# A change to a kernel

A Trainium2 kernel in raw Bass. Each change is traced through the code before it is run; then its result is given, and at the end why.

## The inputs

From the reference program:

~~~python
kernel_name = 'mk_macaron_d1_jaxref_r4_38c966'
~~~

The reference program's inputs, by name, type and shape:

~~~text
L0_attn_x: float32 [4, 512, 512]
L0_attn_w_in: float32 [2560, 512]
L0_attn_w_out: float32 [512, 512]
L0_ffn_switch_w: float32 [8, 262144]
L0_ffn_switch_b: float32 [8]
L0_ffn_w1: float32 [8, 32, 32]
L0_ffn_b1: float32 [8, 32]
L0_ffn_w2: float32 [8, 32, 32]
L0_ffn_b2: float32 [8, 32]
L0_ffn_w3: float32 [512, 512]
L0_ffn_b3: float32 [512]
~~~

## The kernel

This version passes the check below. Parts that the changes do not touch are left out, as marked.

~~~python
from contextlib import ExitStack
import concourse.bass as bass
from concourse import mybir
P = 128
ALU = mybir.AluOpType
ACT = mybir.ActivationFunctionType
AX = mybir.AxisListType
F32 = mybir.dt.float32
F32R = mybir.dt.float32r
BF16 = mybir.dt.bfloat16
B, S, D = 4, 512, 512
NT = S // P
KC = D // P
E, TOPK = 8, 2
HD = 32
HPC = P // HD
CHUNK = 64
ROLES = 4
GUARD = 1e-6
LN_EPS = 1e-5
RMS_EPS = 1.1920928955078125e-07
A_MIN, A_MAX = 0.6, 0.9995
LEAST = 1.2e-38
FB = HD + 1
RT = 4
RC = HD // RT
TABLES = D + 2 * FB * E + 2 * E
PAIR = 2
HALF = PAIR * HD
WIN_PARTS = 1 + KC
PART = KC * D
JOB_A, JOB_V, JOB_K, JOB_G = range(ROLES)
OUT_JOBS = ROLES * KC
IN_JOBS = NT + OUT_JOBS
HEADS = D // HD
H_JOBS = TOPK * KC
HID = 2
class Steps:
    def __init__(self, eng, sem):
        self.eng, self.sem, self.base, self.n = eng, sem, 0, 0
    def mark(self, ins):
        self.n += 1
        ins.then_inc(self.sem, 1)
        return self.base + self.n
    def wait(self, value):
        self.eng.wait_ge(self.sem, value)
    def do(self, ins):
        self.wait(self.mark(ins))
def macaron_kernel(nc, x, w_in, w_out, switch_w, tables_in, w3, out):
    x2_dram = nc.dram_tensor("x2_dram", (B, S, D), F32).ap()
    with ExitStack() as ctx:
        def sb(name, shape, dt=F32, into=ctx):
            return into.enter_context(nc.sbuf_tensor(name, shape, dt))
        def sem(name):
            return ctx.enter_context(nc.semaphore(name))
# ... lines 56 to 97 left out
            prod = sb("prod", [P, TOPK, FB, E], into=region)
            w_diag = sb("w_diag", [P, TOPK, PAIR, HD], into=region)
# ... lines 100 to 110 left out
        xt_hi = sb("xt_hi", [P, KC, S], F32R)
        xt_lo = sb("xt_lo", [P, KC, S], F32R)
# ... lines 113 to 153 left out
        pair_of = sb("pair_of", [P, PAIR])
# ... lines 155 to 171 left out
        lg = sb("lg", [P, B, E])
        probs = sb("probs", [P, B, E])
        eq = sb("eq", [P, B, E])
        ahead = sb("ahead", [P, E, E])
        half_of = sb("half_of", [P, 1])
        red = sb("red", [P, B])
        fence = sb("fence", [P, 1])
        place = sb("place", [P, B, E])
# ... lines 180 to 183 left out
        def weights(of):
            return dict(sel=of[0:2], w1_hi=of[2], w1_lo=of[3], w2_hi=of[4], w2_lo=of[5])
# ... lines 186 to 194 left out
        def is_late(f):
            return isinstance(f, int) and f >= B
        def ffn_set(f):
            return (late1 if f % 2 else late0) if is_late(f) else ffn0
        def ffn_input(f):
            if isinstance(f, int) and f > B:
                return ((xa1, s_xa1, 16), (x1p, s_xa2, 16), (xa, s_xa, 16 * (B + 1)))[f - B - 1]
            if isinstance(f, int) and f == 0:
                return xa, s_x0, NT - 1
            return xa, s_xa, 16 * f
        def late_copy(b, t):
            return t >= NT - 2 and not is_first(b)
        def is_first(f):
            return isinstance(f, int) and f == 0
        def hid_set(f, c):
            if c % 2 == 0:
                return hid0
            return hid1 if is_first(f) or is_late(f) else hid_row
        banks = [ctx.enter_context(nc.psum_tensor(f"bank{i}", [P, 512], F32)) for i in range(8)]
# ... lines 214 to 229 left out
        SW_PARTS = [1, 1, 4, 4]
# ... lines 231 to 250 left out
        s_rn = sem("s_rn")
        s_rs2 = sem("s_rs2")
        s_rna = sem("s_rna")
        s_rm = sem("s_rm")
        s_mix = sem("s_mix")
        s_lg = sem("s_lg")
        s_sh = sem("s_sh")
        s_exp = sem("s_exp")
        s_sel = [sem("s_sel1"), sem("s_sel2")]
        s_b1 = sem("s_b1")
        s_xn = sem("s_xn")
        s_xb = sem("s_xb")
        s_t1 = sem("s_t1")
        s_t1e = sem("s_t1e")
        s_xtl = sem("s_xtl")
        s_h = sem("s_h")
        s_gelu = sem("s_gelu")
        s_hh = sem("s_hh")
        s_hl = sem("s_hl")
# ... lines 270 to 294 left out
        FIRST = ["O0", "O1", "O2", "O3", "W0", "W1", "W2", "W3"]
        ROW = ["A0", "A1", "O0", "O1", "O2", "A2", "O3", "W0", "W1", "W2", "W3", "A3"]
        ROW_OUT = ["A0", "A1", "A2", "W0", "W1", "W2", "W3", "A3"]
# ... lines 298 to 300 left out
        def out_bank(name):
            return x_bank[int(name[1])] if name[0] == "O" else o_bank[int(name[1]) % 2]
        def row_bank(name):
            return x_bank[int(name[1])] if name[0] == "O" else o_bank[ROW_OUT.index(name) % 2]
        last_bank = o_bank + t_bank
        def job_first(name):
            return FIRST.index(name)
        def job_row(b, name):
            return b * len(ROW) + (row_base + ROW.index(name))
        def job_last(name):
            return last_base + int(name[1])
        def b2_of(f):
            if isinstance(f, int):
                return b2_col[:, f % B:f % B + 1]
            return b2_row[:]
        def job_ffn(f, name):
            if is_late(f):
                return job_late(f, name)
            return job_first(name) if isinstance(f, int) and f == 0 else job_row(f - 1, name)
        def job_late(f, name):
            n, r = int(name[1]), f - B
            if name[0] == "O":
                return late_base + (n if r == 0 else KC + 8 * (r - 1) + 2 * n + 1)
            return late_base + KC + (8 * r + 2 * n if r < B - 1 else 8 * (B - 1) + n)
        EVENTS = [(0, t, 0, B) for t in range(NT)]
        EVENTS += [(1, t, 0, B - 1) for t in range(NT)]
        EVENTS += [(1, t, B - 1, B) for t in range(NT)]
        FEW, LAST = NT, 2 * NT
        xn_of = [[xnw, xnr, xnw, xnr], [xnw, xnr, xn_h, xn_z]]
        def normed(n):
            _, t, lo, hi = EVENTS[n]
            if n < FEW + 2:
                return n + 1
            assert n >= LAST
            return n - 1
        LATE_PIECES = []
        for i in range(WIN_PARTS):
            LATE_PIECES.append((NT + ROLES * i, [(8 * i, 8 * i + 8), (40 + 4 * i, 44 + 4 * i)]))
        def mm3(pe, res, a_hi, a_lo, b_hi, b_lo, start, stop, onto=False):
            pe.matmul(res, a_hi, b_hi, start=start, stop=False, skip_group_check=onto)
            pe.matmul(res, a_hi, b_lo, start=False, stop=False, skip_group_check=onto)
            return pe.matmul(res, a_lo, b_hi, start=False, stop=stop, skip_group_check=onto)
# ... lines 343 to 345 left out
            def row_of(src, f):
                return src[f].rearrange("(t p) d -> p t d", p=P)
            def chunk_load(src, t, rows):
                dst = xa if t % 2 == 0 else x1p
                sp.dma_start(dst[:, 0:rows], src[0:rows, t * P:(t + 1) * P, :].rearrange("b p d -> p b d")
                             ).then_inc(s_xr[t % 2], 16)
            def first_load(t):
                sp.dma_start(first_chunk[t][:], x[:, t * P:(t + 1) * P, :].rearrange("b p d -> p b d")
                             ).then_inc(s_xc[t], 16)
            def weight_load(t):
                n = E * D // SW_PARTS[t]
                src = switch_w[:, t].rearrange("p d e c -> p (d e c)")
                dst = route_w[:, t].rearrange("p d e c -> p (d e c)")
                for i in range(SW_PARTS[t]):
                    sp.dma_start(dst[:, i * n:(i + 1) * n], src[:, i * n:(i + 1) * n]).then_inc(s_sw[t][i], 16)
# ... lines 361 to 376 left out
            def store_x2(b, t, src, job):
                sp.wait_ge(s_obf, job + 1)
                sp.dma_start(x2_dram[b, t * P:(t + 1) * P, :], src[:, t, :]).then_inc(s_x2, 16)
# ... lines 380 to 388 left out
            def late_weights(i):
                jobs, spans = LATE_PIECES[i]
                sp.wait_ge(s_in, IN_JOBS * (B - 1) + jobs)
                for g in spans:
                    late_piece(*g)
            def late_piece(lo, hi):
                cols = slice(lo * E * HD, hi * E * HD)
                sp.dma_start(route_w[:].rearrange("p t d e c -> p (t d e c)")[:, cols],
                             switch_w.rearrange("p t d e c -> p (t d e c)")[:, cols]).then_inc(s_swl, 16)
# ... lines 398 to 427 left out
        def _(pe):
# ... lines 429 to 452 left out
            def logits(phase):
                if phase == 1:
                    pe.wait_ge(s_obf, last_base + 2)
                pe.wait_ge(s_mix, phase + 1)
                pe.matmul(o_bank[1][:, 0:B * E], ones[:], lmix[:].rearrange("p b e -> p (b e)"),
                          start=True, stop=True).then_inc(s_lg, 1)
            def t1(f, c, after_row, after_ffn):
                if c == 0:
                    pe.wait_ge(s_xn, NT * (f + 1))
                if after_ffn:
                    pe.wait_ge(s_obf, job_late(f - 1, f"O{c}") + 1)
# ... lines 464 to 473 left out
                    else:
                        rows = xn_0 if isinstance(f, int) and f == B else xnw
                        src = rows[:, t * D + c * P:t * D + (c + 1) * P]
                    tp = pe.matmul(x_bank[c][:, t * P:(t + 1) * P], src, ident[:], is_transpose=True,
                                   start=(t == 0), stop=(t == NT - 1))
                tp.then_inc(s_t1, 1)
            def hidden(f, c, after_row):
                use = ffn_set(f)
                if c == 0:
                    pe.wait_ge(s_sel[0], f + 1)
                pe.wait_ge(s_t1e, KC * f + c + 1)
                pe.wait_ge(s_xtl, KC * f + c + 1)
                for k in range(PAIR):
                    if after_row is not None and c == 0:
                        pe.wait_ge(s_ina, OUT_JOBS * after_row + 15 + k)
                    elif not (isinstance(f, int) and f == 0 and c == 0):
                        pe.wait_ge(s_gelu, H_JOBS * f + PAIR * (c - 1) + k + 1)
                half = [slice(k * HALF, (k + 1) * HALF) for k in range(PAIR)]
                dst = [h_bank[k][:] for k in range(PAIR)]
                for k in range(PAIR):
                    pe.matmul(dst[k], use["w1_hi"][half[k], :], use["xt_hi"][half[k], c, :], start=True, stop=False)
                for k in range(PAIR):
                    pe.matmul(dst[k], use["w1_lo"][half[k], :], use["xt_hi"][half[k], c, :], start=False, stop=False)
                for k in range(PAIR):
                    pe.matmul(dst[k], use["w1_hi"][half[k], :], use["xt_lo"][half[k], c, :], start=False,
                              stop=True).then_inc(s_h, 1)
            def experts_out(f, c):
                use = ffn_set(f)
                if c == 0:
                    pe.wait_ge(s_sel[1], f + 1)
                _, hi, lo = hid_set(f, c)
                for k in range(PAIR):
                    pe.wait_ge(s_hl, H_JOBS * f + PAIR * c + k + 1)
                    out_cols = slice(HALF, 3 * HALF) if k == 0 else slice(0, 2 * HALF)
                    mm = mm3(pe, x_bank[c][:], use["w2_hi"][:].rearrange("p j c -> p (j c)")[:, out_cols],
                             use["w2_lo"][:].rearrange("p j c -> p (j c)")[:, out_cols], hi[:, k, :],
                             lo[:, k, :], False, k == PAIR - 1, True)
                mm.then_inc(s_ob, 1)
            def project(t, bank, a_hi, a_lo, w_hi, w_lo, chunks=range(KC), chunk_wait=lambda k: None):
                tok = slice(t * P, (t + 1) * P)
                for k in chunks:
                    chunk_wait(k)
                    mm = mm3(pe, bank[:], a_hi[:, k, tok], a_lo[:, k, tok], w_hi[:, k, :], w_lo[:, k, :],
                             k == 0, k == KC - 1)
                if chunks[-1] == KC - 1:
                    mm.then_inc(s_ob, 1)
            def w3_tile(f, t, bank, free):
                use = ffn_set(f)
                def z_ready(k):
                    if t == 0:
                        pe.wait_ge(s_obf, job_ffn(f, f"O{k}") + 1)
                if free is not None:
                    pe.wait_ge(s_obf, free + 1)
                project(t, bank, use["z_hi"], use["z_lo"], w3_hi, w3_lo, chunk_wait=z_ready)
            def w3_ahead():
                pe.wait_ge(s_w3h, 1)
                pe.wait_ge(s_w3l, 1)
                bank = out_bank("W0")
                for k in range(KC - 1):
                    pe.wait_ge(s_zh, k + 1)
                    pe.matmul(bank[:], z_hi[:, k, 0:P], w3_hi[:, k, :], start=(k == 0), stop=False)
                    pe.matmul(bank[:], z_hi[:, k, 0:P], w3_lo[:, k, :], start=False, stop=False)
            def w3_behind():
                bank = out_bank("W0")
                for k in range(KC - 1):
                    pe.wait_ge(s_obf, job_first(f"O{k}") + 1)
                    pe.matmul(bank[:], z_lo[:, k, 0:P], w3_hi[:, k, :], start=False, stop=False)
                k = KC - 1
                pe.wait_ge(s_zh, KC)
                pe.matmul(bank[:], z_hi[:, k, 0:P], w3_hi[:, k, :], start=False, stop=False)
                pe.matmul(bank[:], z_hi[:, k, 0:P], w3_lo[:, k, :], start=False, stop=False)
                pe.wait_ge(s_obf, job_first(f"O{k}") + 1)
                pe.matmul(bank[:], z_lo[:, k, 0:P], w3_hi[:, k, :], start=False, stop=True).then_inc(s_ob, 1)
            def w3_late(f, t):
                free = job_late(f, f"W{t - 2}") if t >= 2 else job_late(f - 1, f"W{t + 2}") if f > B else None
                w3_tile(f, t, out_bank(f"W{t}"), free)
            def out_tile(b, t, bank, chunks=range(KC)):
                if t == 0:
                    pe.wait_ge(s_yh, KC * b + chunks[-1] + 1)
                    pe.wait_ge(s_yl, KC * b + chunks[-1] + 1)
                project(t, bank, y_hi, y_lo, wo_hi, wo_lo, chunks)
            def t2(b, t):
                if t == 0:
                    pe.wait_ge(s_gelu, H_JOBS * (b + 1))
                pe.wait_ge(s_xn1, NT * b + t + 1)
                for c in range(KC):
                    tp = pe.transpose(in_bank[t][:, c * P:(c + 1) * P],
                                      xnw[:, t * D + c * P:t * D + (c + 1) * P], ident[:])
                tp.then_inc(s_t2, 1)
# ... lines 563 to 578 left out
            def q_back(b, c):
                pe.wait_ge(s_qn, NT * (b + 1))
                if c >= 2:
                    pe.wait_ge(s_qm, KC * b + c - 1)
                for t in range(NT):
                    mm = pe.transpose(t_bank[c % 2][:, t * P:(t + 1) * P], qn[:, t, c * P:(c + 1) * P], ident[:])
                mm.then_inc(s_qt, 1)
# ... lines 586 to 611 left out
                def do(name, chunks=range(KC)):
                    n, bank = int(name[1]), row_bank(name)
                    if name[0] == "O":
                        experts_out(f, n)
                        return
                    i = ROW_OUT.index(name)
                    free = job_row(b, ROW_OUT[i - 2]) if i >= 2 else job_row(b, ROW[0]) - 1
                    if name[0] == "W":
                        w3_tile(f, n, bank, free)
                    else:
                        if chunks[0] == 0:
                            pe.wait_ge(s_obf, free + 1)
                        if isinstance(b, int) and b == 0 and name == "A0":
                            pe.wait_ge(s_woh, 1)
                            pe.wait_ge(s_wol, 1)
                        out_tile(b, n, bank, chunks)
# ... lines 628 to 704 left out
                        hidden(f + 1, c - 2, None)
            for t in range(NT):
                w3_late(2 * B - 1, t)
        @block.scalar
        def _(act):
            def load_table(func):
                act.activation(table_out[:], two[:], func)
            def route_exp(phase):
                act.wait_ge(s_sh, phase + 1)
                act.activation(probs[:], lg[:], ACT.Exp).then_inc(s_exp, 1)
            def t1_out(f, c):
                use = ffn_set(f)
                act.wait_ge(s_t1, KC * f + c + 1)
                act.activation(use["xt_hi"][:, c, :], x_bank[c][:], ACT.Copy).then_inc(s_t1e, 1)
            def gelu(f, c):
                if c == 0:
                    act.wait_ge(s_b1, f + 1)
                for k in range(TOPK):
                    act.wait_ge(s_h, H_JOBS * f + TOPK * c + k + 1)
                    if not (is_first(f) and c < 2):
                        act.wait_ge(s_hl, H_JOBS * f + TOPK * (c - HID) + k + 1)
                    act.activation(hid_set(f, c)[0][:, k, :], h_bank[k][:], ACT.Gelu,
                                   bias=ffn_set(f)["sel"][1][:, HD:FB]).then_inc(s_gelu, 1)
            def hidden_hi(f, c, read_job):
                src, hi, _ = hid_set(f, c)
                if read_job is not None:
                    act.wait_ge(s_ob, read_job + 1)
                for k in range(TOPK):
                    act.wait_ge(s_gelu, H_JOBS * f + TOPK * c + k + 1)
                    act.activation(hi[:, k, :], src[:, k, :], ACT.Copy).then_inc(s_hh, 1)
            def second_hi(f, c):
                src, hi, _ = hid_set(f, c)
                if c == 0:
                    act.wait_ge(s_sel[1], f + 1)
                elif c >= HID:
                    act.wait_ge(s_ob, job_ffn(f, f"O{c - HID}") + 1)
                act.wait_ge(s_gelu, H_JOBS * f + TOPK * c + TOPK)
                act.activation(hi[:, 1, :], src[:, 1, :], ACT.Copy).then_inc(s_hh, 1)
            def z_out(f, c):
                act.wait_ge(s_ob, job_ffn(f, f"O{c}") + 1)
                use = ffn_set(f)
                act.activation(use["z_hi"][:, c, :], x_bank[c][:], ACT.Identity,
                               bias=b2_of(f)).then_inc(s_zh, 1)
            def ffn(f, begun):
# ... lines 749 to 758 left out
                for c in range(KC):
                    z_out(f, c)
                    if c < 2:
                        gelu(f, c + 2)
                        second_hi(f, c + 2)
            def t2_out(b, between=lambda t: None):
                for t in range(NT):
                    act.wait_ge(s_t2, NT * b + t + 1)
# ... lines 767 to 779 left out
            def y_out(b, c):
                act.wait_ge(s_y, KC * b + c + 1)
                act.activation(y_hi[:, c, :], yt[:], ACT.Copy).then_inc(s_yh, 1)
            def group(b, c, after_a=lambda c: None):
                def bank(r):
                    act.wait_ge(s_in, IN_JOBS * b + NT + ROLES * c + r + 1)
                    return in_bank[(r + 2) % 4][:]
# ... lines 787 to 797 left out
            def q_square(b, t):
                act.wait_ge(s_in, IN_JOBS * b + t + 1)
                if t >= 2:
                    act.wait_ge(s_qr, NT * b + t - 1)
                act.activation(q_sq[t % 2][:], q_bank[t][:], ACT.Square).then_inc(s_sq, 1)
            def attention(b, between=lambda c: None):
                for t in range(NT):
                    q_square(b, t)
                for c in range(KC):
                    group(b, c)
                    between(c)
            def row_ffn(b):
                def begun():
                    y_out(b, KC - 1)
                ffn(b + 1, begun)
                t2_out(b + 1)
                load_table(ACT.Sigmoid)
            def split_in(g):
                act.wait_ge(s_raw[g], 16)
                act.activation(part_hi[g], raw[g], ACT.Copy).then_inc(s_whi, 1)
# ... lines 818 to 850 left out
            def next_row():
                act.wait_ge(s_rs2, NT)
                act.wait_ge(s_xa, 16)
                for t in range(NT):
                    act.activation(xnw[:, t * D:(t + 1) * D], xa[:, t, :], ACT.Identity,
                                   scale=rstd[:, 1, t:t + 1], bias=shift[:, 1, t:t + 1]).then_inc(s_xn, 1)
            def weights(c):
                if c == 0:
                    split_in(4)
                if c == 1:
                    next_row()
                    act.wait_ge(s_wor, 16)
                    act.activation(wo_hi[:], wo_raw[:], ACT.Copy).then_inc(s_woh, 1)
# ... lines 864 to 870 left out
            def route_norm(t):
                act.wait_ge(s_rs2, FEW + t + 1)
                for b in range(B - 1):
                    dst = xn_of[1][t][:].rearrange("p (d b c) -> p d b c", b=B, c=RC)[:, :, b, :]
                    src = (xa if t % 2 == 0 else x1p)[:, b, :].rearrange("p (d c) -> p d c", c=RC)
                    ins = act.activation(dst, src, ACT.Identity, scale=rstd[:, b, t:t + 1], bias=shift[:, b, t:t + 1])
                ins.then_inc(s_rna, 1)
            def row_norm(f, row, dst):
                src, *loaded = ffn_input(f)
                if f == B:
                    act.wait_ge(s_yl, KC * B)
                else:
                    act.wait_ge(s_rm, 2 * NT)
                act.wait_ge(*loaded)
                for t in range(NT):
                    act.activation(dst[:, t * D:(t + 1) * D], src[:, t, :], ACT.Identity,
                                   scale=rstd[:, row, t:t + 1], bias=shift[:, row, t:t + 1]).then_inc(s_xn, 1)
# ... lines 888 to 913 left out
        def _(pool):
            own = Steps(pool, s_po)
            for ap, value in ((ident, 0.0), (diag, 0.0), (heads, 0.0), (row_part, 1.0), (neg_half, -0.5), (two, 2.0), (ones, 1.0),
                              (ahead, 0.0), (half_of, 1.0)):
                own.mark(pool.memset(ap[:], value))
            own.wait(own.n)
            own.mark(pool.affine_select(out=ident_r[:], in_=ident[:], compare_op=ALU.not_equal, fill=1.0, base=0,
                                        pattern=[[-1, P]], channel_multiplier=1))
# ... lines 922 to 941 left out
            own.mark(pool.memset(set0[5][:].bitcast(F32), 0.0))
            own.wait(own.n)
            pool.tensor_tensor(pair_of[:], head_of[:, 0:PAIR], head_of[:, PAIR:HPC], ALU.add).then_inc(s_pc, 1)
            def route_rstd(n):
                _, t, lo, hi = EVENTS[n]
                pool.wait_ge(s_rv, n + 1)
                pool.tensor_tensor(rstd[:, lo:hi, t], mv[:, lo:hi, t, 1], neg_half[:, 0:hi - lo],
                                   ALU.pow).then_inc(s_rp, 1)
                if FEW <= n < LAST:
                    row_shift(n)
            def row_shift(n):
                _, t, lo, hi = EVENTS[n]
                pool.wait_ge(s_rp, n + 1)
                pool.tensor_tensor(shift[:, lo:hi, t], neg_mu[:, lo:hi, t], rstd[:, lo:hi, t],
                                   ALU.mult).then_inc(s_rs2, 1)
            def residual_bias(f, t):
                ap = ffn_input(f)[0][:, t, :]
                pool.wait_ge(s_xn, NT * f + t + 1)
                pool.tensor_tensor(ap, ap, b3_half, ALU.add).then_inc(s_xb, 1)
            def ln_rstd(b):
                for t in range(NT):
                    pool.wait_ge(s_v1, NT * b + t + 1)
                    pool.tensor_tensor(rstd1[:, t:t + 1], mv1[:, t, 1:2], neg_half[:, 0:1],
                                       ALU.pow).then_inc(s_p1, 1)
            def q_rstd(b, t):
                pool.wait_ge(s_ms, NT * b + t + 1)
                pool.tensor_tensor(rs[:, t, :], ms[:, t, :], neg_half[:], ALU.pow).then_inc(s_rs, 1)
            for t in range(NT):
                route_rstd(t)
            for t in range(NT):
                row_shift(t)
            pool.wait_ge(s_b3, 1)
            pool.wait_ge(s_x0, NT - 1)
            pool.wait_ge(s_rn, normed(NT - 1))
            for t in range(NT):
                residual_bias(0, t)
            ln_rstd(0)
            with pool.Fori(0, B - 1) as b:
                for t in range(NT):
                    q_rstd(b, t)
                ln_rstd(b + 1)
            for t in range(NT):
                q_rstd(B - 1, t)
            for c in range(KC):
                route_rstd(FEW + c)
            for n in range(LAST, len(EVENTS)):
                route_rstd(n)
            pool.wait_ge(s_obf, late_base)
            pool.memset(set1[4][:].bitcast(F32), 0.0).then_inc(s_pad, 1)
            pool.memset(set1[5][:].bitcast(F32), 0.0).then_inc(s_pad, 1)
            pool.wait_ge(s_xtl, KC * (B + 1))
            for c in range(KC):
                residual_bias(B, c)
            for f in range(B + 1, 2 * B):
                for c in range(KC):
                    if c in (1, 2) and f + 1 < 2 * B:
                        pool.wait_ge(s_sel[c - 1], f + 2)
                    else:
                        pool.wait_ge(s_obf, job_late(f - 1, f"W{c}") + 1)
                    residual_bias(f, c)
        @block.vector
        def _(ve):
            own = Steps(ve, s_ve)
            def route_src(n):
                phase, t, lo, hi = EVENTS[n]
                slot = first_chunk[t] if phase == 0 else (xa if t % 2 == 0 else x1p)
                return lambda b: x1[:, t, :] if lo > 0 else slot[:, b, :]
            def route_stats(n):
                phase, t, lo, hi = EVENTS[n]
                src = route_src(n)
                if lo == 0:
                    if phase == 0:
                        ve.wait_ge(s_xc[t], 16)
                    else:
                        ve.wait_ge(s_xr[t % 2], 16 * (t // 2 + 1))
                for b in range(lo, hi):
                    m = own.mark(ve.bn_stats(stats[:, b, :], src(b)))
                return m
            def route_var(n, m):
                phase, t, lo, hi = EVENTS[n]
                own.wait(m)
                for b in range(lo, hi):
                    m = own.mark(ve.bn_aggr(mv[:, b, t, :], stats[:, b, :]))
                own.wait(m)
                if n < LAST:
                    ve.tensor_scalar(neg_mu[:, lo:hi, t], mv[:, lo:hi, t, 0], -1.0, None, ALU.mult)
                ve.tensor_scalar(mv[:, lo:hi, t, 1], mv[:, lo:hi, t, 1], LN_EPS, None, ALU.add).then_inc(s_rv, 1)
            def route_norm(n):
                phase, t, lo, hi = EVENTS[n]
                src = route_src(n)
                ve.wait_ge(s_rp, n + 1)
                if phase == 0:
                    ve.tensor_scalar(x1[:, t, :], first_chunk[t][:, 0, :], mv[:, 0, t, 0:1], rstd[:, 0, t:t + 1],
                                     ALU.subtract, ALU.mult).then_inc(s_xn, 1)
                    if t >= 2:
                        ve.wait_ge(s_rm, t - 1)
# ... lines 1038 to 1042 left out
            def choose(phase):
                def over_e(ap):
                    return ap.unsqueeze(2).to_broadcast([P, B, E])
                ve.wait_ge(s_rm, NT * (phase + 1))
                acc = o_bank[0][:, 0:E * RC].rearrange("p (e c) -> p e c", e=E)
                scratch = prod[:].rearrange("p k f e -> p (k f e)")[:, 0:E * RC].rearrange("p (e c) -> p e c", e=E)
                own.do(ve.tensor_tensor(scratch, acc, diag[:].unsqueeze(1).to_broadcast([P, E, RC]), ALU.mult))
                own.do(ve.tensor_reduce(part[:], scratch, AX.X, ALU.add))
                ve.tensor_tensor(lmix[:], part[:].unsqueeze(1).to_broadcast([P, B, E]), over_e(row_of[:]),
                                 ALU.mult).then_inc(s_mix, 1)
                ve.wait_ge(s_lg, phase + 1)
                own.do(ve.tensor_tensor(lg[:], o_bank[1][:, 0:B * E].rearrange("p (b e) -> p b e", b=B),
                                        sw_bias.unsqueeze(1).to_broadcast([P, B, E]), ALU.add))
                pairs = prod[:].rearrange("p k f e -> p (k f e)")[:, 0:B * E * E].rearrange(
                    "p (b j i) -> p b j i", b=B, j=E)
                top = own.mark(ve.tensor_reduce(red[:], lg[:], AX.X, ALU.max))
                own.do(ve.tensor_tensor(pairs, lg[:].unsqueeze(2).to_broadcast([P, B, E, E]),
                                        lg[:].unsqueeze(3).to_broadcast([P, B, E, E]), ALU.subtract))
                n = own.mark(ve.tensor_tensor(pairs, pairs, ahead[:].unsqueeze(1).to_broadcast([P, B, E, E]),
                                              ALU.is_ge))
                own.wait(top)
                ve.tensor_tensor(lg[:], lg[:], over_e(red[:]), ALU.subtract).then_inc(s_sh, 1)
                own.wait(n)
                own.do(ve.tensor_reduce(place[:], pairs, AX.X, ALU.add))
            def gate(phase):
                ve.wait_ge(s_exp, phase + 1)
                own.do(ve.tensor_reduce(red[:], probs[:], AX.X, ALU.add))
                own.do(ve.reciprocal(red[:], red[:]))
                own.do(ve.tensor_tensor(probs[:], probs[:], red[:].unsqueeze(2).to_broadcast([P, B, E]), ALU.mult))
                m = own.mark(ve.scalar_tensor_tensor(out=pick_g[:], in0=place[:], scalar=half_of[:], in1=probs[:],
                                                     op0=ALU.is_equal, op1=ALU.mult))
                n = own.mark(ve.scalar_tensor_tensor(out=eq[:], in0=place[:], scalar=float(TOPK), in1=probs[:],
                                                     op0=ALU.is_lt, op1=ALU.mult))
                own.wait(m)
                m = own.mark(ve.tensor_reduce(gate_p[:], pick_g[:], AX.X, ALU.add))
                own.wait(n)
                own.do(ve.tensor_tensor(eq[:], eq[:], b2_tab.unsqueeze(1).to_broadcast([P, B, E]), ALU.mult))
                own.do(ve.tensor_reduce(b2_col[:], eq[:], AX.X, ALU.add))
                own.wait(m)
            def select(row, f, n, gates=lambda: None):
                use = ffn_set(f)
                w_diag = use["w_diag"]
                if n == 0:
                    prod, out = use["prod"][:, :, 0:HD, :], use["sel"][0]
                    for k in range(TOPK):
                        m = own.mark(ve.scalar_tensor_tensor(
                            out=prod[:, k], in0=place[:, bass.ds(row, 1), :].to_broadcast([P, HD, E]),
                            scalar=float(k), in1=tab[0][:, 0:HD, :], op0=ALU.is_equal, op1=ALU.mult))
                    own.wait(m)
                    for k in range(TOPK):
                        m = own.mark(ve.tensor_reduce(out[:, k, :], prod[:, k], AX.X, ALU.add))
                    own.wait(m)
                    for k in range(TOPK):
                        m = own.mark(ve.tensor_tensor(
                            w_diag[:, k], out[:, k, :].unsqueeze(1).to_broadcast([P, PAIR, HD]),
                            pair_of[:].unsqueeze(2).to_broadcast([P, PAIR, HD]), ALU.mult))
                    own.wait(m)
                    full = w_diag[:].rearrange("p k j c -> p (k j c)")
                    hi, lo = use["w1_hi"][:], use["w1_lo"][:]
                else:
                    prod, out = use["prod"][:, 0], use["sel"][1]
                    own.do(ve.scalar_tensor_tensor(
                        out=prod, in0=place[:, bass.ds(row, 1), :].to_broadcast([P, FB, E]), scalar=half_of[:],
                        in1=tab[1], op0=ALU.is_equal, op1=ALU.mult))
                    ve.tensor_reduce(out[:], prod, AX.X, ALU.add).then_inc(s_b1, 1)
                    gates()
                    ve.wait_ge(s_b1, f + 1)
                    own.do(ve.scalar_tensor_tensor(
                        out=w_diag[:, 0], in0=out[:, 0:HD].unsqueeze(1).to_broadcast([P, PAIR, HD]),
                        scalar=gate_p[:, bass.ds(row, 1)], in1=pair_of[:].unsqueeze(2).to_broadcast([P, PAIR, HD]),
                        op0=ALU.mult, op1=ALU.mult))
                    if is_late(f):
                        ve.wait_ge(s_pad, 2)
                    full = w_diag[:, 0].rearrange("p j c -> p (j c)")
                    hi, lo = use["w2_hi"][:, 1, :], use["w2_lo"][:, 1, :]
                    if not isinstance(f, int):
                        own.mark(ve.tensor_copy(b2_row[:], b2_col[:, bass.ds(row, 1)]))
                own.do(ve.tensor_copy(hi, full))
                ve.tensor_tensor(lo, full, hi, ALU.subtract).then_inc(s_sel[n], 1)
                ve.wait_ge(s_sel[n], f + 1)
            def normalise(f, row):
                src, *loaded = ffn_input(f)
                ve.wait_ge(*loaded)
                for t in range(NT):
                    ve.tensor_scalar(xnw[:, t * D:(t + 1) * D], src[:, t, :], mv[:, bass.ds(row, 1), t, 0],
                                     rstd[:, bass.ds(row, 1), t], ALU.subtract, ALU.mult).then_inc(s_xn, 1)
            def residual_bias(f):
                ve.wait_ge(s_b3, 1)
                for t in range(NT):
                    ap = ffn_input(f)[0][:, t, :]
                    ve.tensor_tensor(ap, ap, b3_half, ALU.add).then_inc(s_xb, 1)
            def split_hidden(f, c, read_job):
                src, hi, lo = hid_set(f, c)
                for k in range(TOPK):
                    ve.wait_ge(s_gelu, H_JOBS * f + TOPK * c + k + 1)
                    if k == 0 and read_job is not None:
                        ve.wait_ge(s_ob, read_job + 1)
                    if k == 1:
                        ve.wait_ge(s_hh, KC * f + c + 1)
                    else:
                        own.do(ve.tensor_copy(hi[:, k, :], src[:, k, :]))
                    ve.tensor_tensor(lo[:, k, :], src[:, k, :], hi[:, k, :], ALU.subtract).then_inc(s_hl, 1)
            def hidden_lo(f, c):
                src, hi, lo = hid_set(f, c)
                for k in range(TOPK):
                    ve.wait_ge(s_hh, H_JOBS * (f - B) + TOPK * c + KC * B + k + 1)
                    ve.tensor_tensor(lo[:, k, :], src[:, k, :], hi[:, k, :], ALU.subtract).then_inc(s_hl, 1)
            def xt_split(f, c):
                ve.wait_ge(s_t1e, KC * f + c + 1)
                use = ffn_set(f)
                ve.tensor_tensor(use["xt_lo"][:, c, :], x_bank[c][:], use["xt_hi"][:, c, :],
                                 ALU.subtract).then_inc(s_xtl, 1)
            def z_split(f, c, bank):
                use = ffn_set(f)
                ve.wait_ge(s_zh, KC * f + c + 1)
                ve.scalar_tensor_tensor(out=use["z_lo"][:, c, :], in0=bank[:], scalar=b2_of(f),
                                        in1=use["z_hi"][:, c, :], op0=ALU.add, op1=ALU.subtract).then_inc(s_obf, 1)
            def w3_add(f, t, job, bank):
                ve.wait_ge(s_xb, NT * f + t + 1)
                ve.wait_ge(s_ob, job + 1)
                ve.tensor_tensor(x1[:, t, :], bank[:], ffn_input(f)[0][:, t, :],
                                 ALU.add).then_inc(s_obf, 1)
            def norm1(f, t):
                ve.wait_ge(s_p1, NT * f + t + 1)
                ve.tensor_scalar(xnw[:, t * D:(t + 1) * D], x1[:, t, :], mv1[:, t, 0:1], rstd1[:, t:t + 1],
                                 ALU.subtract, ALU.mult).then_inc(s_xn1, 1)
            def w3_norm(f, t, job, bank):
                first = isinstance(f, int) and f == 0
# ... lines 1171 to 1196 left out
            def out_add(t, job, bank, src, dst):
                ve.wait_ge(s_ob, job + 1)
                ve.tensor_tensor(dst[:, t, :], src[:, t, :], bank[:], ALU.add).then_inc(s_obf, 1)
            def t2_lo(b, t):
                if late_copy(b, t):
                    ve.wait_ge(s_t2h, NT * b + t + 1)
                else:
                    ve.wait_ge(s_t2a, NT * b + t + 1)
                cols = slice(t * P, (t + 1) * P)
                ve.tensor_tensor(xl[:, :, cols], in_bank[t][:].rearrange("p (c s) -> p c s", c=KC),
                                 xh[:, :, cols], ALU.subtract).then_inc(s_t2v, 1)
            def q_mean(b, t):
                ve.wait_ge(s_sq, NT * b + t + 1)
                ve.tensor_reduce(ms[:, t, :], q_sq[t % 2][:].rearrange("p (h c) -> p h c", c=HD), AX.X,
                                 ALU.add).then_inc(s_qr, 1)
                ve.wait_ge(s_qr, NT * b + t + 1)
                ve.tensor_scalar(ms[:, t, :], ms[:, t, :], 1.0 / HD, RMS_EPS, ALU.mult, ALU.add).then_inc(s_ms, 1)
            def q_scale(b, t):
                ve.wait_ge(s_rs, NT * b + t + 1)
                ve.tensor_tensor(qn[:, t, :].rearrange("p (h c) -> p h c", c=HD),
                                 q_bank[t][:].rearrange("p (h c) -> p h c", c=HD),
                                 rs[:, t, :].unsqueeze(2).to_broadcast([P, HEADS, HD]), ALU.mult).then_inc(s_qn, 1)
            def group(b, c, gap=lambda c: None):
                job = OUT_JOBS * b + ROLES * c
                ve.wait_ge(s_ina, job + JOB_A + 1)
# ... lines 1222 to 1230 left out
                own.do(ve.tensor_tensor(kt[:], kt[:], vt[:], ALU.mult))
                own.wait(pref_done)
                own.do(ve.scalar_tensor_tensor(out=pref[:], in0=pref[:], scalar=1.0, in1=kt[:],
                                               op0=ALU.min, op1=ALU.mult))
                own.do(ve.tensor_tensor_scan(kt[:], decay[:], pref[:], 0.0, ALU.mult, ALU.add))
                ve.wait_ge(s_qt, KC * b + c + 1)
                ve.tensor_tensor(yt[:], t_bank[c % 2][:], kt[:], ALU.mult).then_inc(s_qm, 1)
                ve.wait_ge(s_qm, KC * b + c + 1)
                own.do(ve.tensor_tensor(yt[:], yt[:], vt[:], ALU.subtract))
                ve.wait_ge(s_ina, job + JOB_G + 1)
                own.do(ve.tensor_tensor(yt[:], yt[:], gt[:], ALU.mult))
                ve.tensor_tensor(yt[:], yt[:], vt[:], ALU.add).then_inc(s_y, 1)
            def y_low(b, c):
                ve.wait_ge(s_yh, KC * b + c + 1)
                ve.tensor_tensor(y_lo[:, c, :], yt[:], y_hi[:, c, :], ALU.subtract).then_inc(s_yl, 1)
            def split_in(g):
                ve.wait_ge(s_whi, g + 1)
                ve.tensor_tensor(part_lo[g], raw[g], part_hi[g], ALU.subtract).then_inc(s_wlo, 1)
            def attention(b, before, gap=lambda c: None, between=lambda t: None):
                for t in range(NT):
                    if t >= 1 or not is_first(b):
                        q_mean(b, t)
                    between(t)
                    if t >= 1:
                        q_scale(b, t - 1)
                for c in range(KC):
                    group(b, c, gap)
                    before(c)
                    y_low(b, c)
            for n in range(NT):
                route_var(n, route_stats(n))
                route_norm(n)
            for c in range(KC):
                xt_split(0, c)
            ve.wait_ge(s_small, 16)
            ve.wait_ge(s_pc, 1)
            choose(0)
            select(0, 0, 0)
            select(0, 0, 1, lambda: gate(0))
            split_hidden(0, 0, None)
            split_hidden(0, 1, None)
            ve.wait_ge(s_w3h, 1)
            ve.scalar_tensor_tensor(out=w3_lo[:], in0=w3_raw[:], scalar=0.5, in1=w3_hi[:], op0=ALU.mult,
                                    op1=ALU.subtract).then_inc(s_w3l, 1)
            for c in range(KC):
                if c < 2:
                    split_hidden(0, c + 2, job_first(f"O{c}"))
                z_split(0, c, x_bank[c])
            split_in(0)
            for t in range(NT):
                job = job_first(f"W{t}")
                w3_norm(0, t, job, out_bank(f"W{t}"))
            own.do(ve.memset(starts[:], 0.0))
            def row(b, weights=False):
                def before(c):
                    if weights and c == 1:
                        split_in(4)
                    if weights and c == 2:
                        ve.wait_ge(s_woh, 1)
                        ve.tensor_tensor(wo_lo[:], wo_raw[:], wo_hi[:], ALU.subtract).then_inc(s_wol, 1)
                    if c == 0:
                        select(b + 1, b + 1, 0)
                        select(b + 1, b + 1, 1)
                    if c == 1:
                        if weights:
                            ve.wait_ge(s_xn, 2 * NT)
                        else:
                            normalise(b + 1, b + 1)
# ... lines 1299 to 1334 left out
            def within(c):
                if c < NT - 1:
                    route_var(FEW + c, route_stats(FEW + c))
            def behind(c):
                if c < 2:
                    route_norm(FEW + c)
                elif c == 2:
                    route_var(FEW + NT - 1, route_stats(FEW + NT - 1))
# ... lines 1343 to 1345 left out
                ve.wait_ge(s_obf, job_last(f"A{t}") + 1)
                m = route_stats(LAST + t)
                if t >= 1:
                    route_norm(LAST + t - 1)
                route_var(LAST + t, m)
            route_norm(LAST + NT - 1)
            for c in range(KC):
                xt_split(B, c)
            choose(1)
            select(0, B, 0)
            select(0, B, 1, lambda: gate(1))
            hidden_lo(B, 0)
            ve.wait_ge(s_rm, 2 * NT)
            normalise(B + 1, 1)
            hidden_lo(B, 1)
            for f in range(B, 2 * B):
                for c in range(KC):
                    if f > B:
                        if f > B + 1:
                            ve.wait_ge(s_out[c], 16 * (f - B - 1))
                        elif c == 0:
                            ve.wait_ge(s_x2, 16 * NT * B)
# ... lines 1368 to 1380 left out
                    if f == B and c == 1:
                        select(1, f + 1, 1)
                    if c < 2:
                        hidden_lo(f, c + 2)
                    elif f + 1 < 2 * B:
                        hidden_lo(f + 1, c - 2)
            for t in range(NT):
                ve.wait_ge(s_out[t], 16 * (B - 1))
                w3_add(2 * B - 1, t, job_late(2 * B - 1, f"W{t}"), out_bank(f"W{t}"))
VE_ROW_STEPS = 56
def kernel(**inputs):
    import numpy as np
    import concourse.bacc as bacc
    from concourse.bass_utils import run_bass_kernel_spmd
    a = {k.replace("L0_attn_", "").replace("L0_ffn_", ""): np.asarray(v) for k, v in inputs.items()}
    w_q = a["w_in"][0:D].reshape(D, KC, P).transpose(2, 1, 0).reshape(1, P, PART)
    w_in = a["w_in"].reshape(5, KC, P, KC, P)[[3, 2, 1, 4]].transpose(1, 4, 0, 3, 2).reshape(KC, P, PART)
    tables = np.concatenate([
        np.tile(a["b3"], (P, 1)),
        np.tile(a["w1"].transpose(2, 1, 0).reshape(HD, HD * E), (HPC, 1)), np.zeros((P, E), np.float32),
        np.tile(a["w2"].transpose(2, 1, 0).reshape(HD, HD * E), (HPC, 1)), np.tile(a["b1"].T, (HPC, 1)),
        np.tile(a["b2"].T, (HPC, 1)),
        np.tile(a["switch_b"], (P, 1))], axis=1)
    arrays = {
        "x": a["x"],
        "w_in": np.concatenate([w_q, w_in], axis=0),
        "w_out": a["w_out"].T.reshape(KC, P, D).transpose(1, 0, 2),
        "switch_w": a["switch_w"].reshape(E, NT, P, D // HD, HD).transpose(2, 1, 3, 0, 4),
        "tables": tables,
        "w3": a["w3"].T.reshape(KC, P, D).transpose(1, 0, 2),
    }
    nc = bacc.Bacc("TRN2", target_bir_lowering=False, num_devices=1, dynamic_dma_scratch_size=1024)
    feed, args = {}, []
    for name, arr in arrays.items():
        arr = np.ascontiguousarray(arr)
        feed[f"in_{name}"] = arr
        args.append(nc.dram_tensor(f"in_{name}", arr.shape, mybir.dt.from_np(arr.dtype), kind="ExternalInput").ap())
    args.append(nc.dram_tensor("out_0", (B, S, D), F32, kind="ExternalOutput").ap())
    macaron_kernel(nc, *args)
    r = run_bass_kernel_spmd(nc, [feed], core_ids=[0])
    return r.results[0]["out_0"]
~~~

## The check

Each version is built for the chip and then run in the instruction-level simulator with its race detector on. The run must end, and the outputs must be finite and agree with the reference within bounds. A version can fail by a data race, a semaphore race, a deadlock, NaN or inf, wrong values, a read of memory that it has not written, or a refusal by the build. The simulator fills memory that was never written with NaN and refuses most reads of bytes that still belong to an earlier tile.

## Change 1, to the kernel above

~~~diff
--- before.py
+++ after.py
@@ -257,6 +257,7 @@
         s_sh = sem("s_sh")
         s_exp = sem("s_exp")
         s_sel = [sem("s_sel1"), sem("s_sel2")]
+        s_sel1h = sem("s_sel1h")
         s_b1 = sem("s_b1")
         s_xn = sem("s_xn")
         s_xb = sem("s_xb")
@@ -480,7 +481,7 @@
             def hidden(f, c, after_row):
                 use = ffn_set(f)
                 if c == 0:
-                    pe.wait_ge(s_sel[0], f + 1)
+                    pe.wait_ge(s_sel1h, f + 1)
                 pe.wait_ge(s_t1e, KC * f + c + 1)
                 pe.wait_ge(s_xtl, KC * f + c + 1)
                 for k in range(PAIR):
@@ -493,9 +494,11 @@
                 for k in range(PAIR):
                     pe.matmul(dst[k], use["w1_hi"][half[k], :], use["xt_hi"][half[k], c, :], start=True, stop=False)
                 for k in range(PAIR):
-                    pe.matmul(dst[k], use["w1_lo"][half[k], :], use["xt_hi"][half[k], c, :], start=False, stop=False)
+                    pe.matmul(dst[k], use["w1_hi"][half[k], :], use["xt_lo"][half[k], c, :], start=False, stop=False)
+                if c == 0:
+                    pe.wait_ge(s_sel[0], f + 1)
                 for k in range(PAIR):
-                    pe.matmul(dst[k], use["w1_hi"][half[k], :], use["xt_lo"][half[k], c, :], start=False,
+                    pe.matmul(dst[k], use["w1_lo"][half[k], :], use["xt_hi"][half[k], c, :], start=False,
                               stop=True).then_inc(s_h, 1)
             def experts_out(f, c):
                 use = ffn_set(f)
@@ -711,7 +714,7 @@
                 act.activation(table_out[:], two[:], func)
             def route_exp(phase):
                 act.wait_ge(s_sh, phase + 1)
-                act.activation(probs[:], lg[:], ACT.Exp).then_inc(s_exp, 1)
+                act.activation(probs[:], probs[:], ACT.Exp).then_inc(s_exp, 1)
             def t1_out(f, c):
                 use = ffn_set(f)
                 act.wait_ge(s_t1, KC * f + c + 1)
@@ -973,6 +976,7 @@
             pool.wait_ge(s_b3, 1)
             pool.wait_ge(s_x0, NT - 1)
             pool.wait_ge(s_rn, normed(NT - 1))
+            pool.wait_ge(s_hl, 2 * TOPK)
             for t in range(NT):
                 residual_bias(0, t)
             ln_rstd(0)
@@ -990,6 +994,7 @@
             pool.memset(set1[4][:].bitcast(F32), 0.0).then_inc(s_pad, 1)
             pool.memset(set1[5][:].bitcast(F32), 0.0).then_inc(s_pad, 1)
             pool.wait_ge(s_xtl, KC * (B + 1))
+            pool.wait_ge(s_xn, NT * (B + 2))
             for c in range(KC):
                 residual_bias(B, c)
             for f in range(B + 1, 2 * B):
@@ -1053,17 +1058,24 @@
                 ve.wait_ge(s_lg, phase + 1)
                 own.do(ve.tensor_tensor(lg[:], o_bank[1][:, 0:B * E].rearrange("p (b e) -> p b e", b=B),
                                         sw_bias.unsqueeze(1).to_broadcast([P, B, E]), ALU.add))
-                pairs = prod[:].rearrange("p k f e -> p (k f e)")[:, 0:B * E * E].rearrange(
-                    "p (b j i) -> p b j i", b=B, j=E)
                 top = own.mark(ve.tensor_reduce(red[:], lg[:], AX.X, ALU.max))
-                own.do(ve.tensor_tensor(pairs, lg[:].unsqueeze(2).to_broadcast([P, B, E, E]),
-                                        lg[:].unsqueeze(3).to_broadcast([P, B, E, E]), ALU.subtract))
-                n = own.mark(ve.tensor_tensor(pairs, pairs, ahead[:].unsqueeze(1).to_broadcast([P, B, E, E]),
-                                              ALU.is_ge))
+                rank(0, 1)
                 own.wait(top)
-                ve.tensor_tensor(lg[:], lg[:], over_e(red[:]), ALU.subtract).then_inc(s_sh, 1)
-                own.wait(n)
-                own.do(ve.tensor_reduce(place[:], pairs, AX.X, ALU.add))
+                own.do(ve.tensor_reduce(place[:, 0:1, :], pairs_of(0, 1), AX.X, ALU.add))
+            def pairs_of(lo, hi):
+                return prod[:].rearrange("p k f e -> p (k f e)")[:, 0:(hi - lo) * E * E].rearrange(
+                    "p (b j i) -> p b j i", b=hi - lo, j=E)
+            def rank(lo, hi):
+                pairs, rows = pairs_of(lo, hi), [P, hi - lo, E, E]
+                own.do(ve.tensor_tensor(pairs, lg[:, lo:hi, :].unsqueeze(2).to_broadcast(rows),
+                                        lg[:, lo:hi, :].unsqueeze(3).to_broadcast(rows), ALU.subtract))
+                own.do(ve.tensor_tensor(pairs, pairs, ahead[:].unsqueeze(1).to_broadcast(rows), ALU.is_ge))
+            def shift_logits():
+                ve.tensor_tensor(probs[:], lg[:], red[:].unsqueeze(2).to_broadcast([P, B, E]),
+                                 ALU.subtract).then_inc(s_sh, 1)
+            def choose_rest():
+                rank(1, B)
+                own.do(ve.tensor_reduce(place[:, 1:B, :], pairs_of(1, B), AX.X, ALU.add))
             def gate(phase):
                 ve.wait_ge(s_exp, phase + 1)
                 own.do(ve.tensor_reduce(red[:], probs[:], AX.X, ALU.add))
@@ -1079,7 +1091,7 @@
                 own.do(ve.tensor_tensor(eq[:], eq[:], b2_tab.unsqueeze(1).to_broadcast([P, B, E]), ALU.mult))
                 own.do(ve.tensor_reduce(b2_col[:], eq[:], AX.X, ALU.add))
                 own.wait(m)
-            def select(row, f, n, gates=lambda: None):
+            def select(row, f, n, gates=lambda: None, shifts=lambda: None):
                 use = ffn_set(f)
                 w_diag = use["w_diag"]
                 if n == 0:
@@ -1092,13 +1104,16 @@
                     for k in range(TOPK):
                         m = own.mark(ve.tensor_reduce(out[:, k, :], prod[:, k], AX.X, ALU.add))
                     own.wait(m)
-                    for k in range(TOPK):
-                        m = own.mark(ve.tensor_tensor(
-                            w_diag[:, k], out[:, k, :].unsqueeze(1).to_broadcast([P, PAIR, HD]),
-                            pair_of[:].unsqueeze(2).to_broadcast([P, PAIR, HD]), ALU.mult))
-                    own.wait(m)
+                    wide = [P, TOPK, PAIR, HD]
+                    columns = out[:].unsqueeze(2).to_broadcast(wide)
+                    own_half = pair_of[:].unsqueeze(1).unsqueeze(3).to_broadcast(wide)
+                    hi, lo = use["w1_hi"][:], use["w1_lo"][:]
+                    ve.tensor_tensor(hi.rearrange("p (k j c) -> p k j c", k=TOPK, j=PAIR), columns, own_half,
+                                     ALU.mult).then_inc(s_sel1h, 1)
+                    shifts()
+                    own.do(ve.tensor_tensor(w_diag[:], columns, own_half, ALU.mult))
                     full = w_diag[:].rearrange("p k j c -> p (k j c)")
-                    hi, lo = use["w1_hi"][:], use["w1_lo"][:]
+                    ve.wait_ge(s_sel1h, f + 1)
                 else:
                     prod, out = use["prod"][:, 0], use["sel"][1]
                     own.do(ve.scalar_tensor_tensor(
@@ -1117,7 +1132,8 @@
                     hi, lo = use["w2_hi"][:, 1, :], use["w2_lo"][:, 1, :]
                     if not isinstance(f, int):
                         own.mark(ve.tensor_copy(b2_row[:], b2_col[:, bass.ds(row, 1)]))
-                own.do(ve.tensor_copy(hi, full))
+                if n == 1:
+                    own.do(ve.tensor_copy(hi, full))
                 ve.tensor_tensor(lo, full, hi, ALU.subtract).then_inc(s_sel[n], 1)
                 ve.wait_ge(s_sel[n], f + 1)
             def normalise(f, row):
@@ -1265,10 +1281,11 @@
             ve.wait_ge(s_small, 16)
             ve.wait_ge(s_pc, 1)
             choose(0)
-            select(0, 0, 0)
+            select(0, 0, 0, shifts=shift_logits)
             select(0, 0, 1, lambda: gate(0))
             split_hidden(0, 0, None)
             split_hidden(0, 1, None)
+            choose_rest()
             ve.wait_ge(s_w3h, 1)
             ve.scalar_tensor_tensor(out=w3_lo[:], in0=w3_raw[:], scalar=0.5, in1=w3_hi[:], op0=ALU.mult,
                                     op1=ALU.subtract).then_inc(s_w3l, 1)
@@ -1352,9 +1369,10 @@
             for c in range(KC):
                 xt_split(B, c)
             choose(1)
-            select(0, B, 0)
+            select(0, B, 0, shifts=shift_logits)
             select(0, B, 1, lambda: gate(1))
             hidden_lo(B, 0)
+            choose_rest()
             ve.wait_ge(s_rm, 2 * NT)
             normalise(B + 1, 1)
             hidden_lo(B, 1)
@@ -1387,7 +1405,7 @@
             for t in range(NT):
                 ve.wait_ge(s_out[t], 16 * (B - 1))
                 w3_add(2 * B - 1, t, job_late(2 * B - 1, f"W{t}"), out_bank(f"W{t}"))
-VE_ROW_STEPS = 56
+VE_ROW_STEPS = 54
 def kernel(**inputs):
     import numpy as np
     import concourse.bacc as bacc
~~~

### Trace

1. Hunks, in order.
 - `s_sel1h` is a new semaphore.
 - `hidden` waits at c == 0 on `s_sel1h`. The `w1_hi*xt_lo` product moves second, and the `s_sel[0]` wait sits before the `w1_lo` product.
 - `route_exp` turns `probs` to `probs` instead of `lg` to `probs`.
 - Pool gains `wait_ge(s_hl, 2 * TOPK)` before `residual_bias(0, t)`.
 - Pool gains `wait_ge(s_xn, NT * (B + 2))` before `residual_bias(B, c)`.
 - `choose` ranks only row 0. `pairs_of`, `rank`, `shift_logits` and `choose_rest` are new; `choose_rest` fills `place[:, 1:B, :]`.
 - `select` n == 0 writes `w1_hi` directly, then calls `shifts()`, then fills `w_diag` in one instruction. The `tensor_copy(hi, full)` stays only for n == 1.
 - The callers place `choose_rest()` after `split_hidden(0, 1, None)` in phase 0, and after `hidden_lo(B, 0)` in phase 1.
 - `VE_ROW_STEPS` goes from 56 to 54.

2. Does the step count agree? Per n == 0 select, the old code marked two `w_diag` products and one `tensor_copy`, three in all. The new code has one `own.do` for `w_diag`; the `hi` write increments `s_sel1h`, outside `own`. Three become one, so 56 - 2 = 54. `row` makes one such printed call per trip, so the constant agrees.

3. Can `hidden` read `w1_hi` or `w1_lo` too early? `w1_hi` is written by the instruction carrying `.then_inc(s_sel1h, 1)`, once per f, so f + 1 is the right value: 1 for f = 0, 5 for f = 4, 8 for f = 7. `w1_lo` is written by the instruction carrying the `s_sel[0]` increment, and `pe.wait_ge(s_sel[0], f + 1)` precedes its first use. `xt_lo` is covered by the `s_xtl` wait, which stands before all three products. Each bank group still begins with `start=True` and ends with `stop=True`.

4. Is the Vector chain in `select` ordered? `own.wait(m)` follows the `out` reduces, so `hi` reads finished data. `own.do` finishes `w_diag`, and `ve.wait_ge(s_sel1h, f + 1)` finishes `hi` before the `lo` subtraction. The shapes work: `out` is [P, 2, 32] expanded to [P, 2, 2, 32], `pair_of` is [P, 1, 2, 1] expanded likewise, and `hi` of 128 columns splits as 2·2·32. These are four dims with legal SBUF operands.

5. Softmax path: `top` marks the reduce into `red`, and `own.wait(top)` completes it before `shift_logits`. That writes `probs` and increments `s_sh`; `route_exp` waits `phase + 1`, and `gate` waits `s_exp`. `lg` is no longer overwritten, so the later `rank(1, B)` reads intact logits. `gate` overwrites `red` only after `s_exp`, which follows the subtraction.

6. Do the Pool waits deadlock? `s_hl` >= 4 is reached by `split_hidden(0, 0)` and `(0, 1)`, two increments each. On the printed Vector path they do not need `s_xb`, and Pool's routing work precedes the wait. For the second, 4·6 = 24 on `s_xn` is met by `normalise(B + 1, 1)`, after 20 for f = 4; the Vector queue reaches it before any `w3_add` for f >= 4. No printed cycle appears. Parts of `first_ffn` and `ffn` are left out and are not guessed at.

7. Who writes `place` before each read? In phase 0 `choose(0)` now writes only `place[:, 0:1, :]`. `select(0, 0, 0)` reads row 0, which is written. Next is `select(0, 0, 1, lambda: gate(0))`. Its first product reads `place[:, bass.ds(0, 1), :]`, again written. Then `gates()` runs `gate(0)`.

8. `gate` is unchanged: `scalar_tensor_tensor(out=pick_g[:], in0=place[:], ...)` and `out=eq[:], in0=place[:]`. Both cover [P, 4, 8], rows 1 to 3 included. Their only writer is `choose_rest()`, called after both `split_hidden` calls. Vector issues in program order, and `own.wait(m)` inside `gate` ends it before `choose_rest` begins.

9. Could another line fill rows 1 to 3 first? The printed Pool memsets cover `ident`, `diag`, `heads`, `row_part`, `neg_half`, `two`, `ones`, `ahead` and `half_of`, with no `place`. `place` is named only in `choose`, `choose_rest`, `gate` and `select`. Pool lines 922 to 941 are left out, but the earlier version wrote all of `place` in `choose` and needed no fill. So 24 of the 32 elements per partition are read never written, as NaN.

10. What follows if the read were let through? `is_equal` and `is_lt` against NaN give 0, so `pick_g` and `eq` rows 1 to 3 become 0. Then `gate_p[:, 1:4]` and `b2_col[:, 1:4]` are 0. No later call recomputes them before `select(b + 1, b + 1, 1)` uses `gate_p`; the only other `gate` is phase 1. Rows 1 to 3 would lose their second expert's gated output and their b2 bias: finite, but wrong. In phase 1 `gate(1)` likewise precedes `choose_rest()`, with rows 1 to 3 holding phase 0's ranks against new probabilities.

11. Remaining place: does `choose_rest` disturb `prod`? It uses 3·64 = 192 elements, after the n == 1 product and reduce are complete (`s_b1` was waited), and each `rank` step is an `own.do`. That part is clean.

12. Weighing: the ordering edits, counts and waits hold on the printed lines. The certain fault on every schedule is `gate(0)` reading `place[:, 1:4, :]` before `choose_rest()` writes it. It is met first as a read of never-written memory; wrong gates for rows 1 to 3 are the consequence if that read is not caught. The forecast is failure on the unwritten read, with wrong values as the nearest alternative.

Verdict before the run: it reads memory that it has not written, or goes out of bounds (chance of passing: 4 in 100).

### Result

The version read memory that it had not written, or went out of bounds.

~~~text
RuntimeError: Attempt to read data for sbuf tensor place (id: 114) accessed memory that's partially uninitialized
~~~

## Trying a fix

Step 8 found it: the message names `place`, partially uninitialized because only row 0 was ranked when `gate(0)` read all rows. Step 10's stale ranks in `gate(1)` are the same slip. `choose_rest()` must precede both gates; after the first `select`, `prod` is free.

~~~diff
--- before.py
+++ after.py
@@ -1283,8 +1283,8 @@
             choose(0)
             select(0, 0, 0, shifts=shift_logits)
+            choose_rest()
             select(0, 0, 1, lambda: gate(0))
             split_hidden(0, 0, None)
             split_hidden(0, 1, None)
-            choose_rest()
             ve.wait_ge(s_w3h, 1)
             ve.scalar_tensor_tensor(out=w3_lo[:], in0=w3_raw[:], scalar=0.5, in1=w3_hi[:], op0=ALU.mult,
@@ -1371,7 +1371,7 @@
             choose(1)
             select(0, B, 0, shifts=shift_logits)
+            choose_rest()
             select(0, B, 1, lambda: gate(1))
             hidden_lo(B, 0)
-            choose_rest()
             ve.wait_ge(s_rm, 2 * NT)
             normalise(B + 1, 1)
~~~

Every row of `place` is written and waited for before either gate, while row 0's `w1_hi` and `w1_lo` still come first. The moved instructions lie outside `row`, so 54 stands, and each `own.do` orders `prod` against both selections. The main risk is phase 1: `prod` lives in a region whose reuse may be released by `s_sel[0]` in left-out lines. Chance of passing: 77 in 100.

The patched version passed the check.

The run confirms that ranking rows 1 to 3 before each gate cures the fault, and the risk named for `prod` did not show; the patched version was not run on a chip. It gives up the deferral behind `split_hidden` and `hidden_lo`: those ranks now stand ahead of row 0's second selection. "must precede both gates" holds for `gate` as written: a `gate` split by rows could leave `choose_rest()` after its row 0 part. The phase 1 move was not tested alone.

## Why change 1 failed

The rule is that every element that a Vector instruction such as those in `gate` reads must have been written first, whether or not its result is needed yet. It comes from the check. Before the change the two reads in `gate` were protected by `choose`, which ended with the full write `own.do(ve.tensor_reduce(place[:], pairs, AX.X, ALU.add))`.

A chip would be harmed: `gate_p` and `b2_col` for rows 1 to 3 would come from leftover bytes. In phase 1 those rows of `place` have been written, by phase 0, so `gate(1)` would break no rule on unwritten memory; its stale ranks could show only as wrong values.

The trace in hindsight. The forecast was right. Step 8 decided it, and step 9's 24 of 32 recounts.

Step 10 is false where it says rows 1 to 3 would lose "their second expert's gated output". `gate_p` gives one scalar per partition for the whole second-layer `w_diag[:, 0]`, so zeros there remove the gated output of both experts.

Its NaN comparison result is a guess that no printed line states. Step 9's list of printed Pool memsets is incomplete: `set0[5]`, `set1[4]` and `set1[5]` are also printed, though none of them is `place`. Step 9 leaned on left-out Pool lines; the message settles that nothing had filled all of `place` before the read. Step 10's stale ranks in phase 1 are absent from the patched version, where `choose_rest()` precedes `gate(1)`. The Pool waits and `s_sel1h`, covered in steps 3 and 6, remain in it and passed. Step 11's "clean" was not tested for the deferred place in phase 1: the first run stopped before it, the patched version moves those ranks, and the lines that would show what else uses the region of `prod` are left out.

To carry over. When a computation is split so that part of a buffer is filled later, check every full-width reader, such as `in0=place[:]`, between the first part and the deferred one, not only the readers of the part needed first.
